# A change to a kernel

A Trainium2 kernel in Tile for eight cores. Each change is traced through the code before it is run; then its result is given, and at the end why.

## The inputs

From the reference program:

~~~python
kernel_name = 'mk_conv_preact_d2_conv_nchw384_a4d7be'
~~~

The reference program's inputs, by name, type and shape, before any split over the cores:

~~~text
x: bfloat16 [2, 384, 256, 256]
L0_conv_fft_filter: bfloat16 [384, 8, 5]
L0_conv_w_in: bfloat16 [384, 384]
L0_conv_w_dw: bfloat16 [384, 1, 3, 3]
L0_conv_w_out: bfloat16 [384, 192]
L1_conv_alpha_detail: bfloat16 [1, 384, 1, 1]
~~~

## The kernel

This version passes the check below.

~~~python
from collections import deque
import numpy as np
import ml_dtypes
from concourse import mybir
import concourse.bass as bass
from concourse.libnrt import fabric_of, logical_to_physical_core_id, PhysicalAddress
from concourse.kernels.custom_comms.mesh import tile_mesh_alltoall_device, tile_mesh_allgather_device
BF = mybir.dt.bfloat16
FP = mybir.dt.float32
ACT = mybir.ActivationFunctionType
ALU = mybir.AluOpType
AX = mybir.AxisListType
GR = [list(range(8))]
CH = 578
GD = 36
NCH = 4 * CH
G4 = 17 * 128
GX = 132
def input_shard_spec():
    return {
        "x": (None, None, None, ("core_a", "core_b", "hbm")),
        "L1_conv_alpha_detail": (None, ("core_a", "core_b", "hbm"), None, None),
    }
def _pct(k, n, m, trig="cos"):
    R = (k - 1) / 2.0
    co = np.arange(-(k // 2), k // 2 + 1, dtype=np.float32)
    yy, xx = np.meshgrid(co, co, indexing="ij")
    r = np.sqrt(xx * xx + yy * yy)
    th = np.arctan2(yy, xx)
    rn = r / R
    radial = np.cos(np.pi * n * rn) * (rn <= 1.0 + 1e-06).astype(np.float32)
    ang = np.cos(m * th) if trig == "cos" else np.sin(m * th)
    W = radial * ang
    d = np.abs(W).sum()
    if d > 1e-06:
        W = W / d
    return W.astype(np.float32)
def _px(r, c):
    return r * 16 + c
def _tables():
    t = {}
    B64 = np.zeros((40, 64), np.float32)
    for ky in range(8):
        for kx in range(5):
            w = 1.0 if kx in (0, 4) else 2.0
            for dy in range(8):
                for dx in range(8):
                    B64[ky * 5 + kx, dy * 8 + dx] = w * np.cos(2 * np.pi * (ky * dy + kx * dx) / 8) / 64
    t["b64"] = B64
    selc = np.zeros((64, 64, 128), np.float32)
    for rp in range(8):
        for cp in range(8):
            for cq in range(16):
                for rq in range(8):
                    selc[((rp - rq) % 8) * 8 + (cp - cq) % 8, rp * 8 + cp, _px(rq, cq)] = 1
    pm = np.zeros((128, 2), np.float32)
    pm[np.arange(128), (np.arange(128) % 16) // 8] = 1
    t["pm"] = pm
    t["selc"] = selc
    seld = np.zeros((9, 128, 128), np.float32)
    selh = np.zeros((18, 128, 128), np.float32)
    for ro in range(8):
        for co in range(16):
            o = _px(ro, co)
            for dy in (-1, 0, 1):
                for dx in (-1, 0, 1):
                    tap = (dy + 1) * 3 + dx + 1
                    r, c = ro + dy, co + dx
                    if 0 <= r < 8 and 0 <= c < 16:
                        seld[tap, o, _px(r, c)] = 1
                        continue
                    if r == -1 and 0 <= c < 16:
                        h, st = c, 16
                    elif r == 8 and 0 <= c < 16:
                        h, st = 32 + c, 16
                    elif c == -1 and 0 <= r < 8:
                        h, st = 64 + r, 8
                    elif c == 16 and 0 <= r < 8:
                        h, st = 80 + r, 8
                    else:
                        h, st = {(-1, -1): 96, (-1, 16): 98, (8, -1): 100, (8, 16): 102}[(r, c)], 1
                    selh[tap, o, h] = 1
                    selh[9 + tap, o, h + st] = 1
    t["seld"] = seld
    t["selh"] = selh
    cfg = [(1, 0), (2, 0), (0, 1), (1, 1), (2, 1), (0, 2), (1, 2), (2, 2)]
    def bands(W):
        main = np.zeros((128, 128), np.float32)
        halo = np.zeros((115, 128), np.float32)
        for ro in range(8):
            for co in range(16):
                o = ro * 16 + co
                for dy in range(-2, 3):
                    for dx in range(-2, 3):
                        w = W[dy + 2, dx + 2]
                        if dx * dx + dy * dy > 4:
                            continue
                        r, c = ro + dy, co + dx
                        if 0 <= r < 8 and 0 <= c < 16:
                            main[_px(r, c), o] += w
                            continue
                        if r < 0 or r > 7:
                            if 0 <= c < 16:
                                h = {-2: 0, -1: 16, 8: 64, 9: 80}[r] + c
                            else:
                                h = {(-1, -1): 32, (-1, 16): 33, (8, -1): 96, (8, 16): 97}[(r, c)]
                        else:
                            h = {-2: 34, -1: 42, 16: 98, 17: 106}[c] + r
                        halo[h, o] += w
        return main, halo
    am, ah = bands(_pct(5, 0, 0))
    t["amain"], t["ahalo"] = am, ah
    kcs = np.zeros((8, 128, 256), np.float32)
    khs = np.zeros((8, 115, 256), np.float32)
    eps = np.zeros((8, 1), np.float32)
    for i, (n, m) in enumerate(cfg):
        kcs[i, :, :128], khs[i, :, :128] = bands(_pct(5, n, m, "cos"))
        if m:
            kcs[i, :, 128:], khs[i, :, 128:] = bands(_pct(5, n, m, "sin"))
            eps[i, 0] = 1e-4
    t["kcs"], t["khs"], t["eps"] = kcs, khs, eps
    gm = np.zeros((128, 3, 32), np.float32)
    gmt = np.zeros((32, 3, 128), np.float32)
    for b in range(3):
        for p in range(128):
            gm[p, b, (b * 128 + p) // 12] = 1.0 / 96
            gmt[(b * 128 + p) // 12, b, p] = 1
    t["gm"], t["gmt"] = gm, gmt
    return t
def kernel(tc, ins, outs):
    nc = tc.nc
    x, out = ins["x"], outs[0]
    filt, w_in = ins["L0_conv_fft_filter"], ins["L0_conv_w_in"]
    w_dw, w_out = ins["L0_conv_w_dw"], ins["L0_conv_w_out"]
    alpha = ins["L1_conv_alpha_detail"]
    pid = nc.partition_id()
    fab = fabric_of("TRN2")
    tb = _tables()
    bf = lambda a: np.ascontiguousarray(a).astype(ml_dtypes.bfloat16)
    d_pm = nc.inline_tensor(tb["pm"], "t_pm")
    d_b64 = nc.inline_tensor(tb["b64"], "t_b64")
    d_selc = nc.inline_tensor(bf(tb["selc"]), "t_selc")
    d_seld = nc.inline_tensor(bf(tb["seld"]), "t_seld")
    d_selh = nc.inline_tensor(bf(tb["selh"]), "t_selh")
    d_am = nc.inline_tensor(tb["amain"], "t_am")
    d_ah = nc.inline_tensor(tb["ahalo"], "t_ah")
    d_kcs = nc.inline_tensor(bf(tb["kcs"]), "t_kcs")
    d_khs = nc.inline_tensor(bf(tb["khs"]), "t_khs")
    d_eps = nc.inline_tensor(np.broadcast_to(tb["eps"][:, None, :], (8, 128, 1)).astype(np.float32), "t_eps")
    d_gm = nc.inline_tensor(tb["gm"], "t_gm")
    d_gmt = nc.inline_tensor(tb["gmt"], "t_gmt")
    hot_ = np.zeros((115, 128), np.float32)
    hot_[114] = 1
    d_hot = nc.inline_tensor(hot_, "t_hot")
    d_s4 = nc.inline_tensor(np.repeat(np.eye(4, dtype=np.float32), 32, axis=1), "t_s4")
    d_id = nc.inline_tensor(bf(np.eye(128)), "t_id")
    d_idf = nc.inline_tensor(np.eye(128, dtype=np.float32), "t_idf")
    T_d = [[nc.dram_tensor(f"T_d{b}{h}", [128, 8, 1536], BF) for h in range(2)] for b in range(2)]
    G_d = [[nc.dram_tensor(f"G_d{b}{h}", [128, 8, 768], BF) for h in range(2)] for b in range(2)]
    X_d = [[nc.dram_tensor(f"X_d{b}{h}", [128, 8, 1536], BF) for h in range(2)] for b in range(2)]
    dma = nc.sync.dma_start
    evn = [0]
    def evict(o, i, w=None):
        evn[0] += 1
        if (evn[0] & 1 if w is None else w):
            nc.scalar.copy(o, i)
        else:
            nc.vector.tensor_copy(o, i)
    with tc.sbuf_pool(name="cst", bufs=1) as cst, tc.psum_pool(name="ps", bufs=4) as pp, tc.manual_schedule():
        def ps(dt=FP):
            if dt is FP:
                return pp.tile([128, 2, 512], FP, name="ps", tag="ps")
            return pp.tile([128, 2, 1024], BF, name="psb", tag="ps")
        ident = cst.tile([128, 128], BF, name="ident")
        ones = cst.tile([128, 128], FP, name="ones")
        epst = cst.tile([128, 1], FP, name="epst")
        sc1 = [cst.tile([128, 3, 2], FP, name=f"sc1_{b}") for b in range(2)]
        Xn = [cst.tile([128, 2 * GX + G4], BF, name=f"Xn{i}") for i in range(2)]
        H2 = [cst.tile([115, G4], BF, name=f"H2{i}") for i in range(2)]
        KM = [cst.tile([128, 384], BF, name=f"KM{i}") for i in range(2)]
        KH = [cst.tile([115, 384], BF, name=f"KH{i}") for i in range(2)]
        am = cst.tile([128, 128], FP, name="am")
        ah = cst.tile([115, 128], FP, name="ah")
        hot = cst.tile([115, 128], FP, name="hot")
        idf = cst.tile([128, 128], FP, name="idf")
        epsd = cst.tile([128, 1], FP, name="epsd")
        alb = cst.tile([4, 12], BF, name="alb")
        al4 = cst.tile([4, 12], FP, name="al4")
        sel4 = cst.tile([4, 128], FP, name="sel4")
        al = cst.tile([128, 12], FP, name="al")
        def xload(t, b, q, n, eng=nc.sync):
            eng.dma_start(out=t, in_=x[b, :, q * n:(q + 1) * n, :].rearrange("(k c) h w -> c k (h w)", c=128))
        class GN1:
            def __init__(self, b, pool, n, tag, bufs, eng):
                self.eng = eng
                self.b, self.pool, self.n, self.tag, self.bufs = b, pool, n, tag, bufs
                self.nj = n * 32 // 512
                self.st = pool.tile([128, 3, 16, 6], FP, name="st", tag="st", bufs=1)
            def load(self, q):
                t = self.pool.tile([128, 3, self.n * 32], BF, name="xs", tag=self.tag, bufs=self.bufs)
                xload(t[:], self.b, q, self.n, self.eng)
                return t
            def step(self, q, t):
                for k in range(3):
                    for j in range(self.nj):
                        nc.vector.bn_stats(out=self.st[:, k, q * self.nj + j, :], in_=t[:, k, j * 512:(j + 1) * 512])
            def gather(self):
                pool, st = self.pool, self.st
                mv = pool.tile([128, 3, 2], FP, name="mv", tag="mv", bufs=1)
                for k in range(3):
                    nc.vector.bn_aggr(out=mv[:, k, :], in_=st[:, k])
                sq = pool.tile([128, 3, 1], FP, name="sq", tag="sq", bufs=1)
                nc.vector.tensor_tensor(sq[:], mv[:, :, 0:1], mv[:, :, 0:1], ALU.mult)
                nc.vector.tensor_tensor(mv[:, :, 1:2], mv[:, :, 1:2], sq[:], ALU.add)
                self.every = pool.tile([128, 8, 6], FP, name="every", tag="every", bufs=1)
                tile_mesh_allgather_device(tc, self.every[:], mv[:].rearrange("p a b -> p (a b)"), "R p f -> S p R f", replica_groups=GR, stream="a")
            def finish(self):
                pool = self.pool
                tot = pool.tile([128, 6], FP, name="tot", tag="tot", bufs=1)
                nc.vector.tensor_reduce(tot[:], self.every[:].rearrange("p r f -> p f r"), AX.X, ALU.add)
                pt = ps()
                for k in range(3):
                    nc.tensor.matmul(pt[0:32, 0, 0:2], lhsT=gm[:, k, :], rhs=tot[:, 2 * k:2 * k + 2], start=(k == 0), stop=(k == 2))
                gs_ = pool.tile([32, 2], FP, name="gs_", tag="gs_", bufs=1)
                nc.vector.tensor_copy(gs_[:], pt[0:32, 0, 0:2])
                g2 = pool.tile([32, 2], FP, name="g2", tag="g2", bufs=1)
                nc.vector.tensor_tensor(g2[:, 0:1], gs_[:, 0:1], gs_[:, 0:1], ALU.mult)
                nc.vector.tensor_tensor(g2[:, 0:1], gs_[:, 1:2], g2[:, 0:1], ALU.subtract)
                nc.scalar.activation(g2[:, 1:2], g2[:, 0:1], ACT.Sqrt, bias=epst[0:32, :])
                nc.vector.reciprocal(gs_[:, 1:2], g2[:, 1:2])
                pt = ps()
                for k in range(3):
                    nc.tensor.matmul(pt[:, 0, 2 * k:2 * k + 2], lhsT=gmt[:, k, :], rhs=gs_[:], start=True, stop=True)
                nc.vector.tensor_copy(sc1[self.b][:].rearrange("p a b -> p (a b)"), pt[:, 0, 0:6])
        class L1:
            def __init__(self, lp, kp, nland):
                self.lp = lp
                self.xb = deque((Xn[i], H2[i]) for i in range(2))
                self.xi = {}
                self.look = 1
                self.done = 0
                self.land = [kp.tile([128, 7, 1024], BF, name=f"land{i}") for i in range(nland)]
                self.nl = 0
                self.grp = {}
                self.pend = []
            def load(self, g):
                Xc = self.lp.tile([128, 2, 16, 3, 64], BF, name="Xc", tag="Xc", bufs=1)
                for hf in range(2):
                    dma(out=Xc[:, hf].rearrange("p (r k) c f -> p r (k c f)", k=2), in_=X_d[g // 4][hf][:, :, (g % 4) * 384:(g % 4 + 1) * 384])
                self.grp[g] = [Xc]
            def bn(self, g, part):
                Xc = self.grp[g][0]
                if part == 0:
                    self.st = self.lp.tile([128, 12, 6], FP, name="st1", tag="st1")
                fl = Xc[:].rearrange("p h r e f -> p (h r e f)")
                for j in range(part * 3, part * 3 + 3):
                    nc.vector.bn_stats(out=self.st[:, j, :], in_=fl[:, j * 512:(j + 1) * 512])
            def stat(self, g):
                lp = self.lp
                n = g % 2
                st = self.st
                mv = lp.tile([128, 2], FP, name="mv1", tag="mv1")
                nc.vector.bn_aggr(out=mv[:], in_=st[:])
                sq = lp.tile([128, 4], FP, name="sq1", tag="sq1")
                nc.vector.tensor_tensor(sq[:, 0:1], mv[:, 0:1], mv[:, 0:1], ALU.mult)
                nc.vector.tensor_tensor(mv[:, 1:2], mv[:, 1:2], sq[:, 0:1], ALU.add)
                pt = ps()
                nc.tensor.matmul(pt[:, 0, 0:2], lhsT=ones[:], rhs=mv[:], start=True, stop=True)
                nc.vector.tensor_copy(mv[:], pt[:, 0, 0:2])
                nc.vector.tensor_tensor(sq[:, 0:1], mv[:, 0:1], mv[:, 0:1], ALU.mult)
                nc.vector.tensor_tensor(sq[:, 0:1], mv[:, 1:2], sq[:, 0:1], ALU.subtract)
                nc.scalar.activation(sq[:, 1:2], sq[:, 0:1], ACT.Sqrt, bias=epst[:])
                nc.vector.reciprocal(sq[:, 2:3], sq[:, 1:2])
                nc.vector.tensor_scalar(sq[:, 3:4], sq[:, 1:2], -1.0, None, ALU.add)
                nc.vector.scalar_tensor_tensor(KM[n][:, 0:128], idf[:], sq[:, 3:4], am[:], ALU.mult, ALU.add)
                nc.vector.scalar_tensor_tensor(KH[n][:, 0:128], hot[:], mv[0:115, 0:1], ah[:], ALU.mult, ALU.add)
                self.grp[g] += [mv, sq]
            def norm(self, i):
                g, e = divmod(i, 3)
                Xc, mv, sq = self.grp[g]
                X, H = self.xi[i] = self.xb.popleft()
                xv = X[:, GX:GX + G4].rearrange("p (r c f) -> p r c f", c=4, f=32)
                for hf in range(2):
                    nc.vector.tensor_scalar(xv[:, 0:16, :, hf * 16:hf * 16 + 16], Xc[:, hf, :, e].rearrange("p r (c f) -> p r c f", c=4),
                                            mv[:, 0:1], sq[:, 2:3], ALU.subtract, ALU.mult)
                for h0, h1, src, sh in ((0, 32, X[96:128], -1), (32, 33, X[127:128], -129), (33, 34, X[112:113], 127),
                                        (64, 96, X[0:32], 1), (96, 97, X[15:16], -127), (97, 98, X[0:1], 129),
                                        (34, 42, X[14:128:16], -128), (42, 50, X[15:128:16], -128),
                                        (98, 106, X[0:128:16], 128), (106, 114, X[1:128:16], 128)):
                    dma(out=H[h0:h1, :], in_=src[:, GX + sh:GX + sh + G4])
            def mask(self, i):
                H = self.xi[i][1]
                hm = H[:].rearrange("p (a f) -> p a f", f=32)
                nc.vector.memset(hm[0:34, :, 0:1], 0.0)
                nc.vector.memset(hm[64:98, :, 31:32], 0.0)
            def outs(self):
                for f in self.pend:
                    f()
                self.pend = []
            def rnd(self, i, aux):
                b, lp = i // 12, self.lp
                n = (i // 3) % 2
                ri = i % 12
                bufs = self.xi.pop(i)
                self.xb.append(bufs)
                X = bufs[0][:, GX:GX + G4].rearrange("p (r f) -> p r f", f=128)
                Hh = bufs[1][:].rearrange("p (r f) -> p r f", f=128)
                ot = lp.tile([128, 8, 16, 16], BF, name="ot", tag="ot")
                def front(pc):
                    pt = ps()
                    for u in range(2):
                        nc.tensor.matmul(pt[:, u, 0:384], lhsT=X[:, pc + u, :], rhs=KM[n][:], start=True, stop=False)
                        nc.tensor.matmul(pt[:, u, 0:384], lhsT=Hh[:, pc + u, :], rhs=KH[n][:], start=False, stop=True)
                    sq = lp.tile([128, 2, 256], BF, name="sqr", tag="sqr")
                    nc.scalar.activation(sq[:], pt[:, :, 128:384], ACT.Square)
                    dt = lp.tile([128, 2, 128], BF, name="det", tag="det")
                    nc.vector.tensor_tensor(dt[:], sq[:, :, 0:128], sq[:, :, 128:256], ALU.add)
                    return pt, dt, pc
                def back(pt, dt, pc):
                    nc.scalar.activation(dt[:], dt[:], ACT.Sqrt, bias=epsd[:])
                    for u in range(2):
                        nc.vector.scalar_tensor_tensor(ot[:, :, pc + u, :], dt[:, u].rearrange("p (r c) -> p r c", c=16), al[:, ri:ri + 1],
                                                       pt[:, u, 0:128].rearrange("p (r c) -> p r c", c=16), ALU.mult, ALU.add)
                prev = None
                for pc in range(0, 16, 2):
                    cur = front(pc)
                    if aux:
                        aux.pop(0)()
                    if prev:
                        back(*prev)
                    prev = cur
                    if pc < 14:
                        yield
                back(*prev)
                for f in aux:
                    f()
                if i + 1 < 24:
                    self.mask(i + 1)
                for h in range(2):
                    ld = self.land[self.nl % len(self.land)]
                    self.nl += 1
                    src = ot[:, h * 4:h * 4 + 4].rearrange("p r a c -> p (r a c)")
                    with tc.collective(replica_groups=GR, shared_outs=[ld[:]], sems=1, stream=f"g{self.nl % 2}", alternate_barrier_sems=True) as cc:
                        for arm in tc.SwitchCoreId([mybir.EngineType.Pool], n=128):
                            rank = arm.logical % 8
                            if rank == 0:
                                cc.wait_entry_barrier(synchronizes=[ld[:]])
                                cc.wait_inc(cc.sems[0], INC_TOTAL, acquire=[ld[:]])
                                continue
                            l0 = arm.logical - rank
                            dphys = logical_to_physical_core_id(l0, arm.node_id_4)
                            pa0 = PhysicalAddress.from_phys(dphys, node_id=arm.node_id_4) if isinstance(dphys, int) else dphys
                            mask = fab.reachable_engines(arm.pa.rid, arm.pa.pnc // 2, pa0.rid, pa0.pnc // 2)
                            cc.remote_dma(ld[:, rank - 1, :], src, remote_sem=cc.sems[0], pid=pa0.pnc, routing_id=pa0.rid, dma_engine_mask=mask)
                    ov = out[b].rearrange("(s k) (p r) w -> s k p (r w)", k=48, r=8)[1:8, 4 * ri:4 * ri + 4, :, h * 1024:(h + 1) * 1024]
                    self.pend.append(lambda ov=ov, ld=ld: nc.gpsimd.dma_start(out=ov.rearrange("s k p f -> (k p) s f"), in_=ld[:], cond=(pid == 0)))
                self.outs()
                self.pend.append(lambda: nc.gpsimd.dma_start(out=out[b, 4 * ri:4 * ri + 4].rearrange("c (p r) w -> (c p) (r w)", r=8), in_=ot[:].rearrange("p r a c -> p (r a c)"), cond=(pid == 0)))
                self.outs()
                yield
            def addx(self, pool):
                X = pool.tile([128, 2 * GX + G4], BF, name="Xn2")
                H = pool.tile([115, G4], BF, name="H22")
                nc.gpsimd.memset(X[:], 0.0)
                nc.gpsimd.memset(H[:], 1.0)
                self.xb.appendleft((X, H))
                self.look = 2
            def prep(self, upto):
                tasks = []
                while self.done <= min(upto, 23):
                    j = self.done
                    g = j // 3
                    if j % 3 == 0:
                        tasks += [lambda p=p, g=g: self.bn(g, p) for p in range(4)]
                        tasks.append(lambda g=g: self.stat(g))
                    tasks.append(lambda j=j: self.norm(j))
                    if j % 3 == 2 and g < 7 and g != 3:
                        tasks.append(lambda g=g: self.load(g + 1))
                    self.done += 1
                return tasks
            def steps(self):
                self.load(0)
                yield
                for t in self.prep(0):
                    t()
                    yield
                self.mask(0)
                for i in range(24):
                    aux = self.prep(i + self.look)
                    if i == 9:
                        aux.append(lambda: self.load(4))
                    yield from self.rnd(i, aux)
        with tc.sbuf_pool(name="l0w", bufs=1) as wp:
            winT = wp.tile([128, 3, 384], BF, name="winT")
            woutT = wp.tile([96, 2, 384], BF, name="woutT")
            Wm = wp.tile([128, 48, 128], BF, name="Wm")
            WH = wp.tile([128, 48, 128], BF, name="WH")
            WE = wp.tile([128, 48, 96], BF, name="WE")
            gm = wp.tile([128, 3, 32], FP, name="gm")
            gmt = wp.tile([32, 3, 128], FP, name="gmt")
            Es = [wp.tile([128, 2 * GD + NCH], BF, name=f"Eb{i}") for i in range(2)]
            Hb = [wp.tile([128, NCH], BF, name=f"Hb{i}") for i in range(2)]
            with tc.sbuf_pool(name="prep", bufs=1) as pr, tc.sbuf_pool(name="gnp", bufs=3) as gp:
                gn = GN1(0, gp, 32, "xs", 3, nc.sync)
                xs = [gn.load(q) for q in range(3)]
                nc.vector.memset(epst[:], 1e-5)
                nc.vector.memset(ones[:], 1.0 / 128)
                nat = pr.tile([48, 128], BF, name="nat")
                nc.vector.memset(nat[:], 0.0)
                dma2 = nc.scalar.dma_start
                dma2(out=ident[:], in_=d_id[:])
                for h in range(2):
                    sl = slice(24 * h, 24 * h + 24)
                    ch = bass.ds(pid * 24 + 192 * h, 24)
                    dma2(out=nat[sl, 0:40], in_=filt[ch, :, :].rearrange("a k l -> a (k l)"))
                    dma2(out=nat[sl, 96:105], in_=w_dw[ch, :, :, :].rearrange("a o k l -> a (o k l)"))
                    dma2(out=nat[sl, 64 + 9 * h:73 + 9 * h], in_=w_dw[ch, :, :, :].rearrange("a o k l -> a (o k l)"))
                b64 = pr.tile([40, 64], FP, name="b64")
                dma2(out=b64[:], in_=d_b64[:])
                selt = pr.tile([128, 128, 128], BF, name="selt")
                selc, selh, seld = selt[0:64, 0:64], selt[64:82], selt[96:105]
                pm = pr.tile([128, 2], FP, name="pm")
                wn = pr.tile([128, 3, 384], BF, name="wn")
                wo = pr.tile([128, 3, 192], BF, name="wo")
                dma2(out=pm[:], in_=d_pm[:])
                dma3 = nc.gpsimd.dma_start
                dma3(out=selc, in_=d_selc[:])
                dma3(out=wn[:], in_=w_in[:, :].rearrange("(k c) d -> c k d", c=128))
                dma3(out=seld, in_=d_seld[:])
                dma3(out=wo[:], in_=w_out[:, :].rearrange("(k c) d -> c k d", c=128))
                dma3(out=selh, in_=d_selh[:])
                dma3(out=gm[:], in_=d_gm[:])
                dma3(out=gmt[:], in_=d_gmt[:])
                nc.gpsimd.memset(WE[:], 0.0)
                pb = ps(BF)
                nc.tensor.transpose(pb[:, 0, 0:48], nat[:], ident[0:48, 0:48])
                FT = pr.tile([40, 48], FP, name="FT")
                wtap = pr.tile([128, 48], BF, name="wtap")
                w18, w9 = wtap[64:82], wtap[96:105]
                nc.scalar.copy(FT[:], pb[0:40, 0, 0:48])
                nc.scalar.copy(w18, pb[64:82, 0, 0:48])
                nc.scalar.copy(w9, pb[96:105, 0, 0:48])
                pt = ps()
                nc.tensor.matmul(pt[0:64, 0, 0:48], lhsT=b64[:], rhs=FT[:], start=True, stop=True)
                hh = pr.tile([64, 48], BF, name="hh")
                nc.scalar.copy(hh[:], pt[0:64, 0, 0:48])
                wo2 = pr.tile([128, 3, 2, 96], BF, name="wo2")
                for k in range(3):
                    nc.scalar.copy(wo2[:, k].rearrange("p c (r i) -> p c r i", i=12), wo[:, k, :].rearrange("p (r c i) -> p c r i", c=2, i=12))
                for k in range(3):
                    pb = ps(BF)
                    for j in range(3):
                        nc.tensor.transpose(pb[:, 0, j * 128:(j + 1) * 128], wn[:, j, k * 128:(k + 1) * 128], ident[:])
                    wv = winT[:, k, :].rearrange("p (s a i) -> p s a i", a=2, i=4)
                    for a in range(2):
                        nc.scalar.copy(wv[:, :, a, :], pb[:, 0, a * 192:(a + 1) * 192].rearrange("p (s i) -> p s i", i=4))
                for k in range(3):
                    pb = ps(BF)
                    for cc in range(2):
                        nc.tensor.transpose(pb[0:96, 0, cc * 128:(cc + 1) * 128], wo2[:, k, cc, :], ident[:])
                    nc.scalar.copy(woutT[:, :, k * 128:(k + 1) * 128], pb[0:96, 0, 0:256].rearrange("p (c o) -> p c o", c=2))
                Csb = pr.tile([128, 48, 128], BF, name="Csb")
                Dsb = pr.tile([128, 48, 128], BF, name="Dsb")
                def table(sel, rhs, dst):
                    for g in range(8):
                        pt = ps()
                        for q in range(16):
                            nc.tensor.matmul(pt[:, q // 8, (q % 8) * 48:(q % 8) * 48 + 48], lhsT=sel[:, g * 16 + q, :], rhs=rhs, start=True, stop=True)
                        nc.scalar.copy(dst[:, :, g * 16:g * 16 + 16].rearrange("p c (h o) -> p h o c", h=2),
                                       pt[:, :, 0:384].rearrange("p h (o c) -> p h o c", c=48))
                for g in range(4):
                    pt = ps()
                    for q in range(16):
                        nc.tensor.matmul(pt[:, q // 8, (q % 8) * 48:(q % 8) * 48 + 48], lhsT=selc[:, g * 16 + q, :], rhs=hh[:], start=True, stop=True)
                    for k in range(2):
                        for r2 in range(2):
                            o = (g * 2 + r2) * 16 + k * 8
                            iv = pt[:, r2, 0:384].rearrange("p (o c) -> p o c", c=48)
                            ov = Csb[:, :, o:o + 8].rearrange("p c o -> p o c")
                            nc.scalar.mul(ov, iv, pm[:, k:k + 1])
                table(seld, w9, Dsb)
                for h in range(2):
                    cs = slice(24 * h, 24 * h + 24)
                    nc.gpsimd.tensor_copy(WE[:, cs, 16 * h:16 * h + 16], Csb[:, cs, 112:128])
                    nc.gpsimd.tensor_copy(WE[:, cs, 32 + 16 * h:48 + 16 * h], Csb[:, cs, 0:16])
                    nc.gpsimd.tensor_copy(WE[:, cs, 64 + 8 * h:72 + 8 * h], Csb[:, cs, 15:128:16])
                    nc.gpsimd.tensor_copy(WE[:, cs, 80 + 8 * h:88 + 8 * h], Csb[:, cs, 0:128:16])
                for g in range(6):
                    pt = ps()
                    for q in range(8):
                        j = g * 8 + q
                        nc.tensor.matmul(pt[:, q // 4, (q % 4) * 128:(q % 4) * 128 + 128], lhsT=Csb[:, j, :], rhs=Dsb[:, j, :], start=True, stop=True)
                    nc.scalar.copy(Wm[:, g * 8:(g + 1) * 8, :].rearrange("p (a c) o -> p a (c o)", a=2), pt[:])
                for q in range(8):
                    if q + 3 < 8:
                        xs.append(gn.load(q + 3))
                    gn.step(q, xs[q])
                table(selh, w18, WH)
                for i in range(2):
                    nc.gpsimd.memset(Hb[i][:], 0.0)
                    nc.gpsimd.memset(Es[i][:], 0.0)
                gn.gather()
                gn.finish()
                for o, i_ in ((am, d_am), (ah, d_ah), (hot, d_hot), (idf, d_idf), (sel4, d_s4)):
                    dma3(out=o[:], in_=i_[:])
                dma3(out=epsd[:], in_=d_eps[bass.ds(pid, 1), :, :].rearrange("a p f -> (a p) f"))
                dma3(out=alb[:], in_=alpha[:, :, :, :].rearrange("a (g c) h w -> c (a h w g)", c=4))
                for i in range(2):
                    dma3(out=KM[i][:, 128:384], in_=d_kcs[bass.ds(pid, 1), :, :].rearrange("a p f -> (a p) f"))
                    dma3(out=KH[i][:, 128:384], in_=d_khs[bass.ds(pid, 1), :, :].rearrange("a p f -> (a p) f"))
                    nc.gpsimd.memset(Xn[i][:], 0.0)
                    nc.gpsimd.memset(H2[i][:], 1.0)
            class L0:
                uid = 0
                def __init__(self, b, lp, ngt, nt, nxc, nbig, hq):
                    self.hq = hq
                    self.b, self.lp, self.ngt, self.nt, self.nxc, self.nbig = b, lp, ngt, nt, nxc, nbig
                def a2a(self, dst, src):
                    tile_mesh_alltoall_device(tc, dst[:], src[:], "R p S f -> S p R f", replica_groups=GR, stream="a")
                def phase(self, f):
                    L0.uid += 1
                    with tc.sbuf_pool(name=f"ph{L0.uid}", bufs=2) as self.sp:
                        yield from f()
                def xc_load(self, q):
                    xc = self.sp.tile([128, 3, 512], BF, name="xc", tag="xc", bufs=self.nxc)
                    xload(xc[:], self.b, q, 16)
                    return xc
                def in_conv(self):
                    b, lp = self.b, self.lp
                    xcs = [self.xc_load(q) for q in range(self.nxc)]
                    def relay(q):
                        xc = xcs[q]
                        xr = self.sp.tile([128, 3, 2, 256], BF, name="xr", tag="xr", bufs=3)
                        for blk in range(3):
                            nc.vector.tensor_scalar(xr[:, blk].rearrange("p k (h c) -> p k h c", c=16),
                                                    xc[:, blk].rearrange("p (h k w) -> p k h w", k=2, w=16),
                                                    sc1[b][:, blk, 0:1], sc1[b][:, blk, 1:2], ALU.subtract, ALU.mult)
                        if q + self.nxc < 16:
                            xcs.append(self.xc_load(q + self.nxc))
                        return xr
                    nxt = relay(0)
                    for q in range(16):
                        hf, q8 = divmod(q, 8)
                        if q8 == 0:
                            tl = lp.tile([128, 8, 1536], BF, name="tl", tag="big", bufs=self.nbig)
                            tlv = tl[:].rearrange("p s (j f) -> p (s j) f", f=32)
                        xr = nxt
                        for k in range(2):
                            pt = ps()
                            for u in range(2):
                                for blk in range(3):
                                    nc.tensor.matmul(pt[:, u, 0:384], lhsT=xr[:, blk, k, u * 128:u * 128 + 128], rhs=winT[:, blk, :], start=(blk == 0), stop=(blk == 2))
                            if k == 0 and q < 15:
                                nxt = relay(q + 1)
                            f0 = k * 16 + q8 * 2
                            evict(tlv[:, :, f0:f0 + 2].rearrange("p j f -> p f j"), pt[:, :, 0:384])
                            if k == 0:
                                yield 1.2
                        if q8 == 7:
                            self.a2a(T_d[b][hf], tl)
                        yield 1.2
                def tload(self, s):
                    T = self.sp.tile([128, 2, 8, 8, 32], BF, name="T", tag="T", bufs=self.nt)
                    for hf in range(2):
                        dma(out=T[:, hf].rearrange("p r a f -> p r (a f)"), in_=T_d[self.b][hf][:, :, s * 256:(s + 1) * 256])
                    return T
                def estage(self, s, T):
                    H, Eb = Hb[s % 2], Es[s % 2]
                    for i in range(4):
                        if i == 2:
                            yield 1.1
                        pt = ps()
                        for ab in range(2):
                            nc.tensor.matmul(pt[0:96, 0, :], lhsT=WE[:, ab * 24 + s * 4 + i, :], rhs=T[:, :, :, ab * 4 + i, :], start=(ab == 0), stop=(ab == 1))
                        ov = Eb[0:96, GD + i * CH:GD + (i + 1) * CH].rearrange("p (c f) -> p c f", f=34)[:, 0:16, 0:32].rearrange("p c (h f) -> p h c f", h=2)
                        iv = pt[0:96, 0, :].rearrange("p (h c f) -> p h c f", h=2, c=16)
                        if i % 2:
                            nc.vector.tensor_copy(ov, iv)
                        else:
                            nc.scalar.copy(ov, iv)
                    for h0, h1, src, sh in ((0, 32, Eb[0:32], -1), (32, 64, Eb[32:64], 1), (64, 80, Eb[64:80], -34), (80, 96, Eb[80:96], 34),
                                            (96, 98, Eb[15:32:16], -35), (98, 100, Eb[0:17:16], 33),
                                            (100, 102, Eb[47:64:16], -33), (102, 104, Eb[32:49:16], 35)):
                        self.hq.dma_start(out=H[h0:h1, :], in_=src[:, GD + sh:GD + sh + NCH])
                    yield 1.1
                def zstage(self, s, T, gt):
                    lp = self.lp
                    Hv = Hb[s % 2][:].rearrange("p (a c f) -> p a c f", a=4, f=34)
                    for i in range(4):
                        pt = ps()
                        hv = Hv[:, i, 0:16, 0:32].rearrange("p c (h f) -> p h c f", h=2)
                        for ab in range(2):
                            j = ab * 24 + s * 4 + i
                            nc.tensor.matmul(pt[:, ab, :], lhsT=Wm[:, j, :], rhs=T[:, :, :, ab * 4 + i, :], start=True, stop=False)
                            nc.tensor.matmul(pt[:, ab, :], lhsT=WH[:, j, :], rhs=hv, start=False, stop=True)
                        ga = self.sp.tile([128, 512], BF, name="ga", tag="ga")
                        nc.scalar.activation(ga[:], pt[:, 0, :], ACT.Gelu)
                        ci = (s % 3) * 4 + i
                        ov = gt[:].rearrange("p d (h c f) -> p c h d f", h=2, c=12)[:, ci]
                        nc.vector.tensor_tensor(ov, pt[:, 1, :].rearrange("p (h d f) -> p h d f", h=2, d=8),
                                                ga[:].rearrange("p (h d f) -> p h d f", h=2, d=8), ALU.mult)
                        yield 1.1
                def spec(self):
                    Ts = {i: self.tload(i) for i in range(self.nt)}
                    yield from self.estage(0, Ts[0])
                    for s in range(6):
                        if s < 5:
                            yield from self.estage(s + 1, Ts[s + 1])
                        if s % 3 == 0:
                            gt = self.lp.tile([128, 8, 768], BF, name="gt", tag="gt", bufs=self.ngt)
                        yield from self.zstage(s, Ts.pop(s), gt)
                        if s + self.nt < 6:
                            Ts[s + self.nt] = self.tload(s + self.nt)
                        if s % 3 == 2:
                            self.a2a(G_d[self.b][s // 3], gt)
                def out_conv(self):
                    b, lp = self.b, self.lp
                    xcs = [self.xc_load(q) for q in range(self.nxc)]
                    gsd = {}
                    def gload(hf):
                        gsd[hf] = gs = lp.tile([128, 2, 96, 32], BF, name="gs", tag="gt", bufs=self.ngt)
                        for cc in range(2):
                            dma(out=gs[:, cc].rearrange("p (r c) f -> p r (c f)", c=12), in_=G_d[b][cc][:, :, hf * 384:(hf + 1) * 384])
                    def relay(q):
                        hf, q8 = divmod(q, 8)
                        if q8 == 0 and hf not in gsd:
                            gload(hf)
                        gs = gsd[hf]
                        xc = xcs[q]
                        xr = self.sp.tile([128, 3, 2, 256], BF, name="xr", tag="xr", bufs=3)
                        for blk in range(3):
                            nc.vector.tensor_copy(xr[:, blk].rearrange("p k (h c) -> p k h c", c=16),
                                                  xc[:, blk].rearrange("p (h k w) -> p k h w", k=2, w=16))
                        if q + self.nxc < 16:
                            xcs.append(self.xc_load(q + self.nxc))
                        gc = self.sp.tile([128, 4, 2, 96], BF, name="gc", tag="gc")
                        for k in range(2):
                            f0 = k * 16 + q8 * 2
                            nc.vector.tensor_copy(gc[:, k * 2:k * 2 + 2].rearrange("p u a c -> p u (a c)"),
                                                  gs[:].rearrange("p a c f -> p f (a c)")[:, f0:f0 + 2])
                        if q8 == 0 and hf == 0 and self.ngt > 1:
                            gload(1)
                        return xr, gc
                    def turn(q, gc):
                        pb = ps(BF)
                        for v in range(4):
                            for cc in range(2):
                                nc.tensor.transpose(pb[0:96, 0, (v * 2 + cc) * 128:(v * 2 + cc + 1) * 128], gc[:, v, cc, :], ident[:])
                        gT = self.sp.tile([96, 8, 128], BF, name="gT", tag="gT")
                        evict(gT[:].rearrange("p a b -> p (a b)"), pb[0:96, 0, :], 1)
                        return gT
                    rl = [relay(0), relay(1)]
                    gTs = [turn(0, rl[0][1])]
                    for q in range(16):
                        hf, q8 = divmod(q, 8)
                        if q8 == 0:
                            xl = lp.tile([128, 8, 1536], BF, name="xl", tag="big", bufs=self.nbig)
                            xlv = xl[:].rearrange("p s (g k c f) -> p (s g) k c f", g=4, k=2, c=12)
                        xr, gT = rl[q][0], gTs[q]
                        if q < 15:
                            gTs.append(turn(q + 1, rl[q + 1][1]))
                        if q < 14:
                            rl.append(relay(q + 2))
                        yield .8
                        for k in range(2):
                            pt = ps()
                            for u in range(2):
                                for blk in range(3):
                                    nc.tensor.matmul(pt[:, u, blk * 128:(blk + 1) * 128], lhsT=xr[:, blk, k, u * 128:u * 128 + 128], rhs=ident[:], start=(blk == 0), stop=False)
                                for cc in range(2):
                                    nc.tensor.matmul(pt[:, u, 0:384], lhsT=gT[:, (k * 2 + u) * 2 + cc, :], rhs=woutT[:, cc, :], start=False, stop=(cc == 1))
                            for u in range(2):
                                evict(xlv[:, :, k, :, q8 * 2 + u], pt[:, u, 0:384].rearrange("p (s c) -> p s c", c=12), u)
                            if k == 0:
                                yield .9
                        if q8 == 7:
                            self.a2a(X_d[b][hf], xl)
                        yield .9
            with tc.sbuf_pool(name="l0a", bufs=2) as lp:
                l0 = L0(0, lp, 2, 3, 4, 2, nc.sync)
                gn = GN1(1, lp, 16, "xs", 2, nc.gpsimd)
                xs = []
                for n, _ in enumerate(l0.phase(l0.in_conv)):
                    if n >= 29:
                        if len(xs) < 2:
                            xs.append(gn.load(len(xs)))
                q = 0
                for n, _ in enumerate(l0.phase(l0.spec)):
                    if n % 2 == 1 and q < 16:
                        gn.step(q, xs[q])
                        q += 1
                        if len(xs) < 16:
                            xs.append(gn.load(len(xs)))
                for n, _ in enumerate(l0.phase(l0.out_conv)):
                    if n == 4:
                        gn.gather()
                    elif n == 30:
                        gn.finish()
                nc.vector.tensor_copy(al4[:], alb[:])
                pt = ps()
                nc.tensor.matmul(pt[:, 0, 0:12], lhsT=sel4[:], rhs=al4[:], start=True, stop=True)
                nc.vector.tensor_copy(al[:], pt[:, 0, 0:12])
            with tc.sbuf_pool(name="l1", bufs=2) as lp1, tc.sbuf_pool(name="l1k", bufs=1) as kp:
                l1 = L1(lp1, kp, 2)
                B = l1.steps()
                with tc.sbuf_pool(name="l0b", bufs=2) as lp:
                    l0 = L0(1, lp, 1, 2, 3, 1, nc.sync)
                    state = [0.0, 0]
                    rate = 9 * 8 / 135.0
                    def run(gen):
                        for c in gen:
                            state[0] += c
                            while state[1] < (state[0] - 18) * rate:
                                next(B)
                                state[1] += 1
                    def gap(n):
                        for _ in range(n):
                            next(B)
                    run(l0.phase(l0.in_conv))
                    gap(8)
                    run(l0.phase(l0.spec))
                    gap(8)
                    run(l0.phase(l0.out_conv))
                with tc.sbuf_pool(name="l1x", bufs=1) as xp:
                    l1.land += [xp.tile([128, 7, 1024], BF, name=f"landx{i}") for i in range(3)]
                    l1.addx(xp)
                    for _ in B:
                        pass
INC_TOTAL = 3 * 16 + 4 * 8
~~~

## The check

Each version is built for the chip and then run in the instruction-level simulator with its race detector on. The run must end, and the outputs must be finite and agree with the reference within bounds. A version can fail by a data race, a semaphore race, a deadlock, NaN or inf, wrong values, a read of memory that it has not written, or a refusal by the build. The simulator fills memory that was never written with NaN and refuses most reads of bytes that still belong to an earlier tile. Tile gives a tile its slot at its first write; tiles of one tag take their slots in the order in which the code first writes them, while other ready work may be reordered; a deadlock over slots is found when the kernel is built.

## Change 1, to the kernel above

~~~diff
--- before.py
+++ after.py
@@ -326,6 +326,8 @@
                     cur = front(pc)
                     if aux:
                         aux.pop(0)()
+                    if pc in (0, 4, 8) and self.pend:
+                        self.pend.pop(0)()
                     if prev:
                         back(*prev)
                     prev = cur
@@ -354,15 +356,14 @@
                             cc.remote_dma(ld[:, rank - 1, :], src, remote_sem=cc.sems[0], pid=pa0.pnc, routing_id=pa0.rid, dma_engine_mask=mask)
                     ov = out[b].rearrange("(s k) (p r) w -> s k p (r w)", k=48, r=8)[1:8, 4 * ri:4 * ri + 4, :, h * 1024:(h + 1) * 1024]
                     self.pend.append(lambda ov=ov, ld=ld: nc.gpsimd.dma_start(out=ov.rearrange("s k p f -> (k p) s f"), in_=ld[:], cond=(pid == 0)))
-                self.outs()
                 self.pend.append(lambda: nc.gpsimd.dma_start(out=out[b, 4 * ri:4 * ri + 4].rearrange("c (p r) w -> (c p) (r w)", r=8), in_=ot[:].rearrange("p r a c -> p (r a c)"), cond=(pid == 0)))
-                self.outs()
                 yield
             def addx(self, pool):
                 X = pool.tile([128, 2 * GX + G4], BF, name="Xn2")
                 H = pool.tile([115, G4], BF, name="H22")
-                nc.gpsimd.memset(X[:], 0.0)
-                nc.gpsimd.memset(H[:], 1.0)
+                nc.vector.memset(X[:, 0:GX], 0.0)
+                nc.vector.memset(X[:, GX + 16 * 128:], 0.0)
+                nc.vector.memset(H[:], 1.0)
                 self.xb.appendleft((X, H))
                 self.look = 2
             def prep(self, upto):
@@ -390,6 +391,7 @@
                     if i == 9:
                         aux.append(lambda: self.load(4))
                     yield from self.rnd(i, aux)
+                self.outs()
         with tc.sbuf_pool(name="l0w", bufs=1) as wp:
             winT = wp.tile([128, 3, 384], BF, name="winT")
             woutT = wp.tile([96, 2, 384], BF, name="woutT")
@@ -399,7 +401,7 @@
             gm = wp.tile([128, 3, 32], FP, name="gm")
             gmt = wp.tile([32, 3, 128], FP, name="gmt")
             Es = [wp.tile([128, 2 * GD + NCH], BF, name=f"Eb{i}") for i in range(2)]
-            Hb = [wp.tile([128, NCH], BF, name=f"Hb{i}") for i in range(2)]
+            Hb = [wp.tile([128, NCH], BF, name=f"Hb{i}") for i in range(3)]
             with tc.sbuf_pool(name="prep", bufs=1) as pr, tc.sbuf_pool(name="gnp", bufs=3) as gp:
                 gn = GN1(0, gp, 32, "xs", 3, nc.sync)
                 xs = [gn.load(q) for q in range(3)]
@@ -496,9 +498,8 @@
                         xs.append(gn.load(q + 3))
                     gn.step(q, xs[q])
                 table(selh, w18, WH)
-                for i in range(2):
-                    nc.gpsimd.memset(Hb[i][:], 0.0)
-                    nc.gpsimd.memset(Es[i][:], 0.0)
+                for t in Es + Hb:
+                    nc.gpsimd.memset(t[:], 0.0)
                 gn.gather()
                 gn.finish()
                 for o, i_ in ((am, d_am), (ah, d_ah), (hot, d_hot), (idf, d_idf), (sel4, d_s4)):
@@ -565,7 +566,7 @@
                         dma(out=T[:, hf].rearrange("p r a f -> p r (a f)"), in_=T_d[self.b][hf][:, :, s * 256:(s + 1) * 256])
                     return T
                 def estage(self, s, T):
-                    H, Eb = Hb[s % 2], Es[s % 2]
+                    H, Eb = Hb[s % 3], Es[s % 2]
                     for i in range(4):
                         if i == 2:
                             yield 1.1
@@ -585,7 +586,7 @@
                     yield 1.1
                 def zstage(self, s, T, gt):
                     lp = self.lp
-                    Hv = Hb[s % 2][:].rearrange("p (a c f) -> p a c f", a=4, f=34)
+                    Hv = Hb[s % 3][:].rearrange("p (a c f) -> p a c f", a=4, f=34)
                     for i in range(4):
                         pt = ps()
                         hv = Hv[:, i, 0:16, 0:32].rearrange("p c (h f) -> p h c f", h=2)
@@ -603,9 +604,10 @@
                 def spec(self):
                     Ts = {i: self.tload(i) for i in range(self.nt)}
                     yield from self.estage(0, Ts[0])
+                    yield from self.estage(1, Ts[1])
                     for s in range(6):
-                        if s < 5:
-                            yield from self.estage(s + 1, Ts[s + 1])
+                        if s < 4:
+                            yield from self.estage(s + 2, Ts[s + 2])
                         if s % 3 == 0:
                             gt = self.lp.tile([128, 8, 768], BF, name="gt", tag="gt", bufs=self.ngt)
                         yield from self.zstage(s, Ts.pop(s), gt)
@@ -677,7 +679,7 @@
                             self.a2a(X_d[b][hf], xl)
                         yield .9
             with tc.sbuf_pool(name="l0a", bufs=2) as lp:
-                l0 = L0(0, lp, 2, 3, 4, 2, nc.sync)
+                l0 = L0(0, lp, 2, 4, 4, 2, nc.sync)
                 gn = GN1(1, lp, 16, "xs", 2, nc.gpsimd)
                 xs = []
                 for n, _ in enumerate(l0.phase(l0.in_conv)):
@@ -704,7 +706,7 @@
                 l1 = L1(lp1, kp, 2)
                 B = l1.steps()
                 with tc.sbuf_pool(name="l0b", bufs=2) as lp:
-                    l0 = L0(1, lp, 1, 2, 3, 1, nc.sync)
+                    l0 = L0(1, lp, 1, 4, 3, 1, nc.sync)
                     state = [0.0, 0]
                     rate = 9 * 8 / 135.0
                     def run(gen):
~~~

### Trace

1. Hunks in diff order.
 - `rnd`, top: at `pc in (0, 4, 8)` one entry of `self.pend` is issued.
 - `rnd`, end: both `self.outs()` calls go. Three entries (two reading `ld`, one reading `ot`) stay queued.
 - `addx`: the `X` memset shrinks to two edge ranges; both memsets move from Pool to Vector.
 - `steps`: a final `self.outs()`.
 - `Hb`: 2 to 3 buffers, 4624 bytes more per partition. The memset loop becomes `for t in Es + Hb`.
 - `estage`, `zstage`: `Hb[s % 3]`; `Es[s % 2]` stays.
 - `spec`: `estage` runs two stages ahead.
 - `L0` calls: `nt` goes 3 to 4 (first) and 2 to 4 (second). Tag `T` is 8192 bytes per slot.

2. Deferred outputs, count. Round 0 meets an empty `pend` and leaves three entries. Round 1 pops them at pc 0 (`land[0]`), pc 4 (`land[1]`) and pc 8 (`ot`), then appends its own three. A middle round repeats this, and after round 23 `self.outs()` issues the last three. All 24 rounds are written out. Yields per round stay at 7 + 1, so `next(B)` pacing is unchanged.

3. Closures. The first lambda binds `ov=ov, ld=ld`, so the loop over `h` cannot rebind it. The `ot` lambda binds nothing but reads `b`, `ri`, `ot` from one generator call's own frame, which no later `rnd` call changes. `ri` and `b` keep round i's values.

4. `ot` slots. Tag `ot` has 2 slots. Round i+1 writes the other slot from its first `back` (pc 2). The slot of round i returns in round i+2's first `back`, and its last reader was traced at pc 8 of round i+1. The reader is traced first, and the release includes it.

5. Landing buffers. Can a remote write hit `land[0]` before its delayed read? With two lands, round i+1's h=0 collective is traced at the end of that round, after the pc 0 pop. Core 0 opens the collective with `shared_outs=[ld[:]]`, naming the buffer whose read must finish before the senders proceed. The remote senders are admitted by its entry barrier, so the delayed DMA is covered.
 When `l1.land` grows to five in mid-round, queued lambdas keep their `ld` objects. They are popped by pc 8, or earlier in that round, before the next collective picks `nl % 5`. If the switch falls after the pops, nothing is queued. Reuse distance only grows.

6. Pool queue. The output DMAs move behind any `a2a` or GroupNorm collective traced between. Could core 0's Pool wait on something that needs the moved DMA? The DMA precedes the next collective on its own land in program order, and collectives keep their relative order on all cores. Each wait points to earlier work, so no cycle closes. No collective's wait or increment line is changed; `cc.wait_inc(cc.sems[0], INC_TOTAL, ...)` stays in place.

7. `addx`. X has 2*132 + 2176 = 2440 columns. The memsets cover 0..131 and 2180..2439. `norm` writes `xv[:, 0:16]`, with columns f 0..15 and 16..31 from `hf` 0 and 1 and all four c, so 132..2179 is complete. The halo DMAs, with shifts from -129 to 129, read 3..2436, all inside written bytes after `norm`. Front reads 132..2179 only.
 H still gets 1.0 everywhere, so row 114 (used by `hot`) is 1 and rows 50..63 stay finite. Vector memset of bf16 in SBUF is legal, and 4360 bytes is an aligned start. The slots reuse `l0b` space; Tile makes the first write wait on the released tiles, and those are all traced earlier.

8. `Hb` and `Es`. All three `Hb` and both `Es` are zeroed by `nc.gpsimd.memset(t[:], 0.0)`, so rows 104..127 that `WH` contracts over are zero, not NaN. At s=0: estages 0, 1, 2 fill Hb 0, 1, 2; zstage(0) reads Hb 0. At s=1: estage(3) writes Hb 0, after zstage(0)'s matmuls in the trace; zstage(1) reads Hb 1. At s=3: estage(5) writes Hb 2, last read by zstage(2); zstage(5) reads Hb 2. Values match their stage.
 estage(2) rewrites Es 0 after estage(0)'s halo DMAs were traced, and Tile orders that write after them. Pads of `Eb` are still never written after the memset. Batch 1 restarts at Hb 0 after batch 0's zstage(3); also tracked.

9. `T` with four slots. Tiles 0..3 are loaded first. At s=0 `Ts[2]` exists; at s=1 `Ts[3]`. `Ts[4]` is loaded at the end of s=0 and read at s=2; `Ts[5]` is loaded at the end of s=1 and read at s=3. No KeyError occurs. T 4 takes T 0's slot after zstage(0), its last reader. On the SP queue tload(4) waits for zstage(0), whose halo DMAs precede it, so it cannot block its own producer. Yields remain 6*2 + 24 = 36, so the 16 GN steps at odd n still fit. `pt` order only permutes; each is evicted in the stage that makes it.

10. Space, in bytes with each tile rounded to 32.
 - `cst`: 256+512+32+64+9792+8704+1536+1536+2048+32+32+64+512+64 = 25184.
 - `l0w`: 2304+1536+12288+12288+9216+384+1536+9536+13920 = 63008. Running 88192.
 - First pass: `big` 49152, `gt` 24576, `xs` 6144, `st` 1152, small 352: 81376. Spec phase: T 32768, `ga` 2048. Peak 204384.
 - Second pass: `l1` = Xc 12288 + 576 + 64 + 64 + ot 8192 + sqr 2048 + det 1024 = 24256; `l1k` 2*14336 = 28672; running 141120. `l0b`: 24576 + 12288 = 36864; 177984. Spec phase 34816: 212800.

11. Limit. The Trainium skill's SBUF page gives 224 KiB active less 16 KiB descriptor scratch, about 208 KiB = 212992 bytes. The second pass fits with almost nothing left. Is anything else resident? No printed line allocates more; a hidden constant of the builder or a helper's staging could take the margin, and that is not printed. out_conv needs only 9216+9216+3072+4096 = 25600, and the `l1x` peak is 141120 + 43008 + 4896 + 4352 = 193376. The prep phase, with `selt` 32768 and two 12288 tables, stays near 171000.

12. Weighing. Orders, indices and initial contents close. The riskiest new access is the late read of `ld` against the next remote write, closed by `shared_outs=[ld[:]]` of the collective opened after the pc 0 and pc 4 pops. The one remaining danger is a build refusal for space in batch 1's spec phase, where printed tiles come to 212800 bytes of about 208 KiB. On the printed lines it fits, so a pass is forecast, with refusal as the alternative.

Verdict before the run: it passes the check (chance of passing: 66 in 100).

### Result

The version passed the check.

## Why change 1 passed

A near version read memory that it had not written, or went out of bounds:

~~~text
concourse.bass_interp.WorkerFailure: Worker process crashed during simulation: 1 (exit code 1), 2 (exit code 1), 3 (exit code 1), 4 (exit code 1), 5 (exit code 1), 6 (exit code 1), 7 (exit code 1), 8 (exit code 1)
Worker 1 raised RuntimeError: Attempt to read data for sbuf tensor H22_7304 (id: 513) accessed memory that's potentially conflicting with
- xr_6845 (line 632, id: 498)
(The other workers' errors are in this exception's `raised`, and on stderr.)
~~~

From that version to this one:

~~~diff
--- before.py
+++ after.py
@@ -364,5 +364,5 @@
                 nc.vector.memset(X[:, 0:GX], 0.0)
                 nc.vector.memset(X[:, GX + 16 * 128:], 0.0)
-                nc.vector.memset(H[96:115, :], 1.0)
+                nc.vector.memset(H[:], 1.0)
                 self.xb.appendleft((X, H))
                 self.look = 2
~~~

`addx` creates the third halo tile, "H22", in space that a phase pool opened inside `l0b` has given up. The front matmul uses `lhsT=Hh[:, pc + u, :]`, so it reads all 115 partitions. The halo DMAs in `norm` write rows 0..49 and 64..113 only. Rows 50..63 and row 114 therefore depend on the memset. Row 114 carries the 1 that `hot` multiplies. Rows 50..63 meet zero weights, but they must still be written.

`nc.vector.memset(H[:], 1.0)` covers them all.

The near version had `memset(H[96:115, :], 1.0)`, which supplies row 114 and leaves rows 50..63 unwritten. Its message names "H22_7304" as the tile read and "xr_6845" as conflicting. The reading instruction is not named, but in the printed code the front matmul is the only one that reads `H`, and it spans those rows.

The rule, that most reads of bytes that still belong to an earlier tile are refused, comes from the stated check, and the message shows it for this read. The zero weights in `KH` do not excuse the read. In the starting kernel, `nc.gpsimd.memset(H[:], 1.0)` gave the same protection.

The shortened X memset is sound: columns 0..131 and 2180..2439 are set, and `norm` fills 132..2179.

On a chip. No chip run of this version is shown, and a pass in the simulator leaves that open.

The trace in hindsight. The forecast was right. Step 7 decided it: "rows 50..63 stay finite" with the full H memset.

Step 5 is false at "Reuse distance only grows". `B` is advanced 55 + 16 = 71 times: 7 yields of start-up and 8 rounds of 8. The switch to five lands therefore comes with `nl` = 16, and 16 % 5 = 1 picks `land[1]`, used last at `nl` = 15: distance 1, down from 2. The queued read of `land[1]` is still issued at pc 4 of round 8, before that collective, so the order holds. The switch falls between rounds 7 and 8, not "in mid-round", with all three entries of round 7 queued. Step 7's "The slots reuse `l0b` space" is also off: the message names "xr_6845", a tile of a phase pool opened inside `l0b`, and by step 10's sizes X and H lie past the end of `l0b` at 177984.

The pass settles step 11's doubt about space, 212800 bytes of about 208 KiB, which rested on unseen builder allocations.

To carry over. When a memset of a fresh tile in reused space is narrowed or moved, list the partitions its later writers fill and compare them with every partition the matmul contracts over, zero-weight rows included.
